# A change to a kernel

A Trainium2 kernel in raw Bass. Each change is traced through the code before it is run; then its result is given, and at the end why.

## The inputs

From the reference program:

~~~python
kernel_name = 'mk_decoder_postln_d1_seqx_r8_62f0ae'
~~~

The reference program's inputs, by name, type and shape:

~~~text
x: float32 [2, 256, 128]
ctx_1024: float32 [2, 512, 128]
L0_attn_w_qkv: float32 [384, 128]
L0_attn_w_out: float32 [128, 128]
L0_attn_q_norm_w: float32 [8]
L0_attn_k_norm_w: float32 [8]
L0_xattn_Wq_c: float32 [128, 128]
L0_xattn_bq_c: float32 [128]
L0_xattn_Wk_s: float32 [128, 128]
L0_xattn_bk_s: float32 [128]
L0_xattn_Wv_s: float32 [128, 128]
L0_xattn_bv_s: float32 [128]
L0_xattn_Wq_s: float32 [128, 128]
L0_xattn_bq_s: float32 [128]
L0_xattn_Wk_c: float32 [128, 128]
L0_xattn_bk_c: float32 [128]
L0_xattn_Wv_c: float32 [128, 128]
L0_xattn_bv_c: float32 [128]
L0_xattn_Wg: float32 [128, 256]
L0_xattn_bg: float32 [128]
L0_ffn_router_scale: float32 [128]
L0_ffn_router_w: float32 [128, 8]
L0_ffn_gating_w: float32 [8, 2, 256, 128]
L0_ffn_linear_w: float32 [8, 256, 128]
L0_ffn_per_expert_scale: float32 [8]
~~~

## The kernel

This version passes the check below. Parts that the changes do not touch are left out, as marked.

~~~python
from contextlib import ExitStack
import concourse.bass as bass
from concourse import mybir
F32 = mybir.dt.float32
BF16 = mybir.dt.bfloat16
U16 = mybir.dt.uint16
U32 = mybir.dt.uint32
ALU = mybir.AluOpType
ACT = mybir.ActivationFunctionType
AX = mybir.AxisListType
P = 128
B, T, C = 2, 256, 128
H, D = 16, 8
L = 512
E, HID = 8, 256
N = B * T
NT = N // P
HT = HID // P
M = B * H
BLOCKS = 3
PIECES = 3
LOWEST = -1e30
Q_PIECE = (0, 1, 2, 0, 1, 0)
K_PIECE = (0, 0, 0, 1, 1, 2)
CF = {"ident": (0, 128), "cos": (128, 384), "sin": (384, 640), "mean8": (640, 768), "pair": (768, 832)}
CB = {"ident": (0, 128), "mask": (128, 256), "sel_expert": (256, 256 + E * P)}
WX = ["Wq_c", "Wk_s", "Wv_s", "Wq_s", "Wk_c", "Wv_c", "Wg_c", "Wg_s"]
SM = {"bq_c": 0, "bk_s": 1, "bv_s": 2, "bq_s": 3, "bk_c": 4, "bv_c": 5, "bg": 6, "q_norm": 7, "k_norm": 8,
      "router_scale": 9, "router_w": 10, "expert_scale": 18}
SMW = 26
def post_norm_decoder(nc, xT, x_tok, ctxT, w_qkv, w_out, w_x, small, gating, linear, const_f, const_b, out):
    ctx = ExitStack()
    def sb(name, shape, dt=F32):
        return ctx.enter_context(nc.sbuf_tensor(name, shape, dt))
    def sem(name):
        return ctx.enter_context(nc.semaphore(name))
    with ctx:
# ... lines 38 to 50 left out
        warm = sb("warm", [P, 512], BF16)
        def constf(name):
            return cf[:, CF[name][0]:CF[name][1]]
        def constb(name, rows=P):
            return cb[0:rows, CB[name][0]:CB[name][1]]
        def wx(name):
            return wx_s[:, WX.index(name), :]
        def smcol(name, n=1):
            return sm_s[:, SM[name]:SM[name] + n]
        ident = constf("ident")
        identb = constb("ident")
        sel_expert = constb("sel_expert", PIECES * E).rearrange("r (e m) -> r e m", e=E)
        cos = constf("cos").rearrange("p (o t) -> p o t", o=1)
        sin = constf("sin").rearrange("p (o t) -> p o t", o=1)
        arena = sb("arena", [P, 7 * 2 * N])
        at = [0]
        def later(n):
            at[0] += n
            assert at[0] <= 7 * 2 * N
            return arena[:, at[0] - n:at[0]]
        def early(i):
            return arena[:, i * 2 * N:(i + 1) * 2 * N].rearrange("p (i n) -> p i n", i=2)
        sq, lnms, rstd, rot_c, rot_s, rot, qkn = (early(i) for i in range(7))
        res = sb("res", [P, 2, N])
        piece = sb("piece", [P, 2, PIECES, N], BF16)
        Q6 = sb("Q6", [P, H, N], BF16)
        K6 = sb("K6", [P, H // 2, N], BF16)
        V9 = sb("V9", [P, NT, H, D + 1])
        nmax = sb("nmax", [P, M, 2])
        probs = sb("probs", [P, 4, BLOCKS * P])
        probsT = sb("probsT", [P, 4, BLOCKS * P])
        rsum = sb("rsum", [P, B, 2, H])
        attn = sb("attn", [P, NT, H, D])
        attnT = sb("attnT", [P, N])
        qscale = sb("qscale", [P, 1])
        pre = sb("pre", [P, 3, NT, C])
        stats = sb("stats", [P, 3, NT, 6])
        mv = sb("mv", [P, 3, NT, 2])
        lnv = sb("lnv", [P, 3, NT])
# ... lines 90 to 98 left out
        QcT = sb("QcT", [P, N])
        KcT = sb("KcT", [P, N])
        Vc = sb("Vc", [P, NT, C])
        nm1 = sb("nm1", [P, NT])
        sum1 = sb("sum1", [P, NT])
        r1 = sb("r1", [P, NT])
        P1 = sb("P1", [P, B, 2, L])
        P1n = sb("P1n", [P, B, 2, L])
        P2 = sb("P2", [P, B, 4, T])
        gd = sb("gd", [P, B, T])
        mixT = sb("mixT", [P, B, T])
        PT1 = later(2048).rearrange("p (b k q) -> p b k q", b=B, k=4)
        nm2 = sb("nm2", [P, 8])
        sum2 = sb("sum2", [P, 8])
        r2 = sb("r2", [P, 8])
        pair_r = sb("pair_r", [P, 8, 64])
        PT2 = later(1024).rearrange("p (b k q) -> p b k q", b=B, k=2)
# ... lines 116 to 134 left out
        lower = sb("lower", [P, E, E])
# ... lines 136 to 146 left out
        psum = ctx.enter_context(nc.psum_tensor("psum", [P, 8, 512], F32))
        banks = [psum[:, i, :] for i in range(8)]
        XBANKS = ((6, 0, 1), (7, 2, 3))
        FBANKS = (4, 5, 0)
        SPREAD, DOWN = 6, (1, 2)
        def bk(b, i):
            return banks[XBANKS[b]["ABC".index(i)]]
        def score_bank(m):
            return banks[m % 4 if m < H else 2 + m % 2]
        def trans_bank(m):
            return banks[4 + m % 2]
        qs = nc.dram_tensor("q_pieces", [H, PIECES, D, N], BF16).ap()
        ks = nc.dram_tensor("k_rows", [H, len(K_PIECE), D, N], BF16).ap()
        names = """in_x in_wqkv in_small in_cf in_cb in_ctx in_wx in_xtok in_wout in_gat in_lin
            zeroed_q zeroed_k zeroed_v consts eps
            proj vproj sq_done ms_done rs_done rot_done qkn_done p0 p1 p2 r1d r2d q_saved k_saved q6_in k6_in vp_done
            ctx_mm ctx_ev s_done max_done exp_done t_mm t_done_v t_done_a pv_done attn_done attnT_mm attnT_done
            wout_done pre_done mv_done rsln_done xn_done x2n_done xt_mm xt_done x2t_mm x2t_done
            qkc_mm qkc_done vc_mm vc_done s1_mm nm1_done exp1_done p1n_done pt1_mm pt1_done
            s2_mm nm2_done exp2_done pair_done pt2_mm pt2_done c2s_mm s2c_mm c2s_done s2c_done gate_mm eg_done gate_read mix_done
            mix_mm rw_done v2_done rr2_done logit_mm logit_done ex_done comb_done combT_mm combT_done bc_mm x2c_done warm_ready
            gates_mm gl_done act_done out_mm y_ready stored chain_v chain_a chain_p""".split()
        S = {n: sem(n) for n in names}
        SCALE = float(D) ** -0.5
        XSCALE = float(C) ** -0.5
        def transposed(m):
            return (S["t_done_a"], m // 4 + 1) if m % 4 == 3 else (S["t_done_v"], m - m // 4 + 1)
        block = ctx.enter_context(nc.Block())
        @block.sync
        def _(sp):
# ... lines 177 to 186 left out
            for odd in range(2):
                src = qs.rearrange("(p o) n d t -> o (n d) p t", o=2)[odd]
                for at, n in q_rows:
                    r0 = 64 * odd + at * D
                    sp.dma_start(Q6[r0:r0 + n * D, odd:H:2, :], src[0:n * D]).then_inc(S["q6_in"], 16)
            sp.wait_ge(S["k6_in"], 2 * 16)
            sp.dma_start(x_s[:, :, :], x_tok).then_inc(S["in_xtok"], 16)
# ... lines 194 to 202 left out
        def _(pool):
            chain = [0]
            def link(ins):
                chain[0] += 1
                ins.then_inc(S["chain_p"], 1)
                pool.wait_ge(S["chain_p"], chain[0])
            nc.gpsimd.memset(eps_rms[:, :], 1e-6)
            nc.gpsimd.memset(eps_ln[:, :], 1e-5).then_inc(S["eps"], 1)
            nc.gpsimd.memset(K6[:, :, :].bitcast(U32), 0).then_inc(S["zeroed_k"], 1)
            nc.gpsimd.memset(V9[:, :, :, :], 1.0).then_inc(S["zeroed_v"], 1)
            link(nc.gpsimd.memset(lower[:, :, :], 0.0))
            nc.gpsimd.affine_select(out=lower[:, :, :], in_=lower[:, :, :], compare_op=ALU.is_ge, fill=1.0, base=0,
                                    pattern=[[-1, E], [1, E]], channel_multiplier=0).then_inc(S["consts"], 1)
            pool.wait_ge(S["p0"], 2)
            nc.gpsimd.tensor_tensor(res[:, 1, :], qkn[:, 1, :], piece[:, 1, 0, :], ALU.subtract).then_inc(S["r2d"], 1)
            pool.wait_ge(S["p1"], 2)
            pool.wait_ge(S["r2d"], 1)
            nc.gpsimd.tensor_tensor(piece[:, 1, 2, :], res[:, 1, :], piece[:, 1, 1, :], ALU.subtract).then_inc(S["r2d"], 1)
        @block.scalar
        def _(act):
            chain = [0]
            def link(ins):
                chain[0] += 1
                ins.then_inc(S["chain_a"], 1)
                act.wait_ge(S["chain_a"], chain[0])
            A = nc.scalar.activation
# ... lines 229 to 235 left out
            for i in range(2):
                act.wait_ge(S["proj"], 1 + 2 * i)
                A(sq[:, i, :], banks[2 * i], ACT.Square).then_inc(S["sq_done"], 1)
            for i in range(2):
                act.wait_ge(S["ms_done"], i + 1)
                link(A(lnms[:, i, :], banks[5 + i], ACT.Ln, bias=eps_rms[:, :]))
                A(rstd[:, i, :], lnms[:, i, :], ACT.Exp, scale=-0.5).then_inc(S["rs_done"], 1)
            act.wait_ge(S["qkn_done"], 1)
            A(piece[:, 0, 0, :], qkn[:, 0, :], ACT.Copy).then_inc(S["p0"], 1)
            act.wait_ge(S["qkn_done"], 2)
            A(piece[:, 1, 0, :], qkn[:, 1, :], ACT.Copy).then_inc(S["p0"], 1)
            def save_k(n):
                for row, p in enumerate(K_PIECE):
                    if p == n:
                        act.dma_start(ks[:, row], piece[:, 1, n, :]).then_inc(S["k_saved"], 16)
# ... lines 251 to 262 left out
            for odd in range(2):
                src = ks.rearrange("(p o) n d t -> o (n d) p t", o=2)[odd]
                act.dma_start(K6[64 * odd:64 * odd + len(K_PIECE) * D, :, :], src).then_inc(S["k6_in"], 16)
            act.wait_ge(S["ctx_mm"], 1)
            A(KsT[:, 0, :], banks[0], ACT.Identity, bias=smcol("bk_s")).then_inc(S["ctx_ev"], 1)
            act.wait_ge(S["ctx_mm"], 2)
            A(KsT[:, 1, :], banks[1], ACT.Identity, bias=smcol("bk_s")).then_inc(S["ctx_ev"], 1)
            act.wait_ge(S["ctx_mm"], 5)
            A(Vs[:, 0:4, :], banks[4].rearrange("p (t c) -> p t c", t=4), ACT.Copy).then_inc(S["ctx_ev"], 1)
            act.wait_ge(S["ctx_mm"], 6)
            A(Vs[:, 4:8, :], banks[5].rearrange("p (t c) -> p t c", t=4), ACT.Copy).then_inc(S["ctx_ev"], 1)
            def exps(m):
                act.wait_ge(S["max_done"], m + 1)
                if m >= 4:
                    act.wait_ge(S["t_mm"], m - 3)
                A(probs[:, m % 4, 0:T], score_bank(m)[:, 0:T], ACT.Exp, bias=nmax[:, m, 1:2])
                A(probs[:, m % 4, T:T + P], score_bank(m)[:, T:T + P], ACT.Exp, bias=nmax[:, m, 0:1]).then_inc(S["exp_done"], 1)
            def trans_out(m):
                act.wait_ge(S["t_mm"], m + 1)
                if m >= 4:
                    act.wait_ge(S["pv_done"], m - 3)
                A(probsT[:, m % 4, :], trans_bank(m)[:, 0:BLOCKS * P], ACT.Copy).then_inc(S["t_done_a"], 1)
            def heads(first, last):
                for m in range(first, last):
                    if m < M:
                        exps(m)
                    if m >= 2 and (m - 2) % 4 == 3:
                        trans_out(m - 2)
            def rs_norm(i, b):
                act.wait_ge(S["mv_done"], 2 * i + b + 1)
                link(A(lnv[:, i, 2 * b:2 * b + 2], mv[:, i, 2 * b:2 * b + 2, 1], ACT.Ln, bias=eps_ln[:, :]))
                A(rs_ln[:, i, 2 * b:2 * b + 2], lnv[:, i, 2 * b:2 * b + 2], ACT.Exp, scale=-0.5).then_inc(S["rsln_done"], 1)
            def v_out(b):
                act.wait_ge(S["vc_mm"], b + 1)
                A(Vc[:, 2 * b:2 * b + 2, :], bk(b, "B")[:, 0:T].rearrange("p (t c) -> p t c", t=2), ACT.Copy).then_inc(S["vc_done"], 1)
            def exp1(b):
                for t in (2 * b, 2 * b + 1):
                    act.wait_ge(S["nm1_done"], t + 1)
                    A(P1[:, b, t % 2, :], bk(b, "CB"[t % 2]), ACT.Exp, bias=nm1[:, t:t + 1], accum_out=sum1[:, t:t + 1]).then_inc(S["exp1_done"], 1)
            def exp2(b, half):
                for s in (2 * half, 2 * half + 1):
                    t = 4 * b + s
                    act.wait_ge(S["nm2_done"], 2 * b + half + 1)
                    A(P2[:, b, s, :], bk(b, "AC"[s // 2])[:, (s % 2) * T:(s % 2 + 1) * T], ACT.Exp, bias=nm2[:, t:t + 1],
                      accum_out=sum2[:, t:t + 1]).then_inc(S["exp2_done"], 1)
            def pt1_out(b):
                for t in (2 * b, 2 * b + 1):
                    act.wait_ge(S["pt1_mm"], t + 1)
                    A(PT1[:, b, :, (t % 2) * P:(t % 2 + 1) * P], bk(b, "BA"[t % 2]).rearrange("p (k q) -> p k q", k=4),
                      ACT.Copy).then_inc(S["pt1_done"], 1)
            def gate_exp(b):
                act.wait_ge(S["gate_mm"], b + 1)
                A(eg[:, b * T:(b + 1) * T], bk(b, "C")[:, 0:T], ACT.Exp, scale=-1.0, bias=nbg[:, :]).then_inc(S["eg_done"], 1)
            def c2s_out(b):
                act.wait_ge(S["c2s_mm"], b + 1)
                A(c2s[:, b * T:(b + 1) * T], bk(b, "B")[:, 0:T], ACT.Identity, bias=smcol("bv_s")).then_inc(S["c2s_done"], 1)
            def rms2(b):
                t2 = slice(2 * b, 2 * b + 2)
                act.wait_ge(S["v2_done"], b + 1)
                link(A(lnms2[:, t2], ms2[:, t2], ACT.Ln, bias=eps_rms[:, :]))
                A(rr2[:, t2], lnms2[:, t2], ACT.Exp, scale=-0.5).then_inc(S["rr2_done"], 1)
            def route(b):
                act.wait_ge(S["logit_done"], b + 1)
                A(ex[:, 2 * b:2 * b + 2, :], shift[:, 2 * b:2 * b + 2, :], ACT.Exp).then_inc(S["ex_done"], 1)
            def gelus(n):
                act.wait_ge(S["gates_mm"], n + 1)
                if n >= 4:
                    act.wait_ge(S["act_done"], n - 3)
                A(gl[:, n % 4, :], banks[FBANKS[n % 3]][:, 0:T], ACT.Gelu_apprx_tanh).then_inc(S["gl_done"], 1)
            heads(0, 21)
            rs_norm(0, 0)
            heads(21, 24)
            v_out(0)
            heads(24, 26)
            exp1(0)
            heads(26, 27)
            exp2(0, 0)
            heads(27, 28)
            exp2(0, 1)
            heads(28, 29)
            pt1_out(0)
            heads(29, M + 2)
            c2s_out(0)
            rs_norm(0, 1)
            gate_exp(0)
            v_out(1)
            rs_norm(1, 0)
            exp1(1)
            rms2(0)
            exp2(1, 0)
# ... lines 353 to 371 left out
        def _(dve):
            chain = [0]
            def link(ins):
                chain[0] += 1
                ins.then_inc(S["chain_v"], 1)
                dve.wait_ge(S["chain_v"], chain[0])
            V = nc.vector
            V.memset(warm[:, :], 0.0).then_inc(S["warm_ready"], 1)
            V.memset(Q6[:, :, :].bitcast(U32), 0).then_inc(S["zeroed_q"], 1)
            dve.wait_ge(S["in_small"], 16)
            V.tensor_scalar(nbg[:, :], smcol("bg"), -1.0, None, ALU.mult)
            link(V.tensor_scalar(qscale[:, :], smcol("q_norm"), SCALE, None, ALU.mult))
            V.tensor_scalar(rw[:, :], smcol("router_w", E), smcol("router_scale"), XSCALE, ALU.mult, ALU.mult).then_inc(S["rw_done"], 1)
            dve.wait_ge(S["in_cf"], 16)
            for i in range(2):
# ... lines 387 to 392 left out
            for i, w in enumerate((qscale[:, :], smcol("k_norm"))):
                dve.wait_ge(S["rs_done"], i + 1)
                dve.wait_ge(S["rot_done"], i + 1)
                V.scalar_tensor_tensor(out=qkn[:, i, :], in0=rot[:, i, :], scalar=w, in1=rstd[:, i, :],
                                       op0=ALU.mult, op1=ALU.mult).then_inc(S["qkn_done"], 1)
            dve.wait_ge(S["p0"], 1)
            dve.wait_ge(S["qkn_done"], 1)
            V.tensor_tensor(res[:, 0, :], qkn[:, 0, :], piece[:, 0, 0, :], ALU.subtract).then_inc(S["r1d"], 1)
            dve.wait_ge(S["vproj"], 1)
            dve.wait_ge(S["zeroed_v"], 1)
            V.tensor_copy(V9[:, :, :, 0:D].rearrange("p t h d -> p (t h) d"),
                          banks[4].rearrange("p (n d) -> p n d", d=D)).then_inc(S["vp_done"], 1)
            dve.wait_ge(S["p1"], 1)
            dve.wait_ge(S["r1d"], 1)
            V.tensor_tensor(piece[:, 0, 2, :], res[:, 0, :], piece[:, 0, 1, :], ALU.subtract).then_inc(S["p2"], 1)
            for b in range(B):
                dve.wait_ge(S["ctx_mm"], 3 + b)
                V.tensor_scalar(QsT[:, b, :], banks[2 + b], smcol("bq_s"), XSCALE, ALU.add, ALU.mult).then_inc(S["ctx_ev"], 1)
            def maxes(m):
                dve.wait_ge(S["s_done"], m + 1)
                V.tensor_reduce(nmax[:, m, 1:2], score_bank(m)[:, 0:T], AX.X, ALU.max, negate=True)
                V.tensor_reduce(nmax[:, m, 0:1], score_bank(m)[:, T:T + P], AX.X, ALU.max, negate=True).then_inc(S["max_done"], 1)
            def trans_out(m):
                dve.wait_ge(S["t_mm"], m + 1)
                if m >= 4:
                    dve.wait_ge(S["pv_done"], m - 3)
                V.tensor_copy(probsT[:, m % 4, :], trans_bank(m)[:, 0:BLOCKS * P]).then_inc(S["t_done_v"], 1)
            def heads(first, last):
                for m in range(first, last):
                    if m < M:
                        maxes(m)
                    if m >= 2 and (m - 2) % 4 != 3:
                        trans_out(m - 2)
            def attn_norm(b):
                dve.wait_ge(S["pv_done"], H * (b + 1))
                acc = banks[6 + b][:, 0:2 * H * (D + 1)].rearrange("p (n d) -> p n d", d=D + 1)
                r = rsum[:, b, :, :].rearrange("p t (h o) -> p (t h) o", o=1)
                link(V.reciprocal(r, acc[:, :, D:D + 1]))
                V.tensor_tensor(attn[:, 2 * b:2 * b + 2, :, :].rearrange("p t h d -> p (t h) d"), acc[:, :, 0:D],
                                r.broadcast_to([P, 2 * H, D]), ALU.mult).then_inc(S["attn_done"], 1)
            def attnT_out(b):
                dve.wait_ge(S["attnT_mm"], b + 1)
                V.tensor_copy(attnT[:, b * T:(b + 1) * T], bk(b, "B")[:, 0:T]).then_inc(S["attnT_done"], 1)
            def norm_in(i, b, psum, other, mm, count):
                t2 = slice(2 * b, 2 * b + 2)
                dve.wait_ge(S[mm], count)
                link(V.tensor_tensor(pre[:, i, t2, :], psum, other[:, t2, :], ALU.add))
                for t in (2 * b, 2 * b + 1):
                    ins = V.bn_stats(stats[:, i, t, :], pre[:, i, t, :])
                link(ins)
                for t in (2 * b, 2 * b + 1):
                    ins = V.bn_aggr(mv[:, i, t, :], stats[:, i, t, :])
                ins.then_inc(S["mv_done"], 1)
            def norm_out(i, b, dst, done):
                dve.wait_ge(S["rsln_done"], 2 * i + b + 1)
                dve.wait_ge(S["mv_done"], 2 * i + b + 1)
                for t in (2 * b, 2 * b + 1):
                    V.tensor_scalar(dst[:, t, :], pre[:, i, t, :], mv[:, i, t, 0:1], rs_ln[:, i, t:t + 1],
                                    ALU.subtract, ALU.mult).then_inc(S[done], 1)
            def v2(b):
                t2 = slice(2 * b, 2 * b + 2)
                dve.wait_ge(S["rsln_done"], 2 + b + 1)
                link(V.tensor_tensor(lnms2b[:, t2], mv[:, 1, t2, 1], rs_ln[:, 1, t2], ALU.mult))
                V.tensor_tensor(ms2[:, t2], lnms2b[:, t2], rs_ln[:, 1, t2], ALU.mult).then_inc(S["v2_done"], 1)
            def xT_out(i, b):
                dst = (x1T, x2T)[i]
                dve.wait_ge(S[("xt_mm", "x2t_mm")[i]], b + 1)
                V.tensor_copy(dst[:, b * T:(b + 1) * T], bk(b, "A")[:, 0:T]).then_inc(S[("xt_done", "x2t_done")[i]], 1)
            def qk_out(b):
                dve.wait_ge(S["qkc_mm"], b + 1)
                c = slice(b * T, (b + 1) * T)
                V.tensor_scalar(QcT[:, c], bk(b, "A")[:, 0:T], smcol("bq_c"), XSCALE, ALU.add, ALU.mult)
                V.tensor_scalar(KcT[:, c], bk(b, "A")[:, T:2 * T], smcol("bk_c"), None, ALU.add).then_inc(S["qkc_done"], 1)
            def max1(b):
                for t in (2 * b, 2 * b + 1):
                    dve.wait_ge(S["s1_mm"], t + 1)
                    V.tensor_reduce(nm1[:, t:t + 1], bk(b, "CB"[t % 2]), AX.X, ALU.max, negate=True).then_inc(S["nm1_done"], 1)
            def max2(b, s):
                dve.wait_ge(S["s2_mm"], 2 * b + s + 1)
                V.tensor_reduce(nm2[:, 4 * b + 2 * s:4 * b + 2 * s + 2], bk(b, "AC"[s]).rearrange("p (h k) -> p h k", h=2),
                                AX.X, ALU.max, negate=True).then_inc(S["nm2_done"], 1)
            def p1_norm(b):
                for t in (2 * b, 2 * b + 1):
                    dve.wait_ge(S["exp1_done"], t + 1)
                    link(V.reciprocal(r1[:, t:t + 1], sum1[:, t:t + 1]))
                    V.tensor_scalar(P1n[:, b, t % 2, :], P1[:, b, t % 2, :], r1[:, t:t + 1], None, ALU.mult).then_inc(S["p1n_done"], 1)
            def pairs(b):
                dve.wait_ge(S["exp2_done"], 4 * (b + 1))
                link(V.reciprocal(r2[:, 4 * b:4 * b + 4], sum2[:, 4 * b:4 * b + 4]))
                for s in range(4):
                    t = 4 * b + s
                    ins = V.tensor_scalar(pair_r[:, t, :], constf("pair"), r2[:, t:t + 1], None, ALU.mult)
                ins.then_inc(S["pair_done"], 1)
            def pt2_out(b):
                dve.wait_ge(S["pt2_mm"], b + 1)
                V.tensor_copy(PT2[:, b, :, :], bk(b, "C").rearrange("p (k q) -> p k q", k=2)).then_inc(S["pt2_done"], 1)
            def s2c_out(b):
                c = slice(b * T, (b + 1) * T)
                dve.wait_ge(S["s2c_mm"], b + 1)
                V.tensor_scalar(s2c[:, c], bk(b, "A")[:, 0:T], smcol("bv_c"), None, ALU.add).then_inc(S["s2c_done"], 1)
                dve.wait_ge(S["s2c_done"], b + 1)
                dve.wait_ge(S["c2s_done"], b + 1)
                link(V.tensor_tensor(diff[:, c], c2s[:, c], s2c[:, c], ALU.subtract))
            def mix(b):
                c = slice(b * T, (b + 1) * T)
                dve.wait_ge(S["eg_done"], b + 1)
                link(V.tensor_scalar(eg1[:, c], eg[:, c], 1.0, None, ALU.add))
                link(V.reciprocal(gate[:, c], eg1[:, c]))
                link(V.tensor_tensor(gd[:, b, :], gate[:, c], diff[:, c], ALU.mult))
                V.tensor_tensor(mixT[:, b, :], gd[:, b, :], s2c[:, c], ALU.add).then_inc(S["mix_done"], 1)
            def logits(b):
                t2 = slice(2 * b, 2 * b + 2)
# ... lines 505 to 527 left out
                def wide(ap):
                    return ap.rearrange("p (t o) -> p t o", o=1).broadcast_to([P, 2, E])
# ... lines 530 to 541 left out
            def combT_out(b):
                dve.wait_ge(S["combT_mm"], b + 1)
                V.tensor_copy(combT[:, b * T:(b + 1) * T], bk(b, "B").bitcast(BF16)[0:PIECES * E, 0:T]).then_inc(S["combT_done"], 1)
            pairview = lambda ap: ap[:, 0:T].rearrange("p (t c) -> p t c", t=2)
            def norm1_in(b):
                dve.wait_ge(S["in_xtok"], 16)
                norm_in(0, b, pairview(bk(b, "A")), x_s, "wout_done", b + 1)
            def norm2_in(b):
                norm_in(1, b, pairview(bk(b, "B")), x1, "mix_mm", b + 1)
            def norm3_in(b):
                norm_in(2, b, pairview(banks[DOWN[b]]), x2, "out_mm", E * HT * (b + 1))
            def scaled(m):
                b, e = m // E, m % E
                dve.wait_ge(S["bc_mm"], m + 1)
                dve.wait_ge(S["x2t_done"], b + 1)
                V.tensor_tensor(x2c[:, b, e, :], x2T[:, b * T:(b + 1) * T], banks[SPREAD][:, 0:T], ALU.mult).then_inc(S["x2c_done"], 1)
            def acts_of(n):
                dve.wait_ge(S["gl_done"], n + 1)
                if n >= 4:
                    dve.wait_ge(S["out_mm"], n - 3)
                V.tensor_tensor(acts[:, n % 4, :], banks[FBANKS[n % 3]][:, T:2 * T], gl[:, n % 4, :], ALU.mult).then_inc(S["act_done"], 1)
            def x1_out(b):
                norm_out(0, b, x1, "xn_done")
            def x2_out(b):
                norm_out(1, b, x2, "x2n_done")
            def y_out(b):
                norm_out(2, b, y_s, "y_ready")
            heads(0, 19)
            attn_norm(0)
            heads(19, 20)
            attnT_out(0)
            heads(20, 21)
            norm1_in(0)
            heads(21, 22)
            x1_out(0)
            heads(22, 23)
            xT_out(0, 0)
# ... lines 579 to 588 left out
            pairs(0)
            heads(28, 29)
            pt2_out(0)
            heads(29, M + 2)
            s2c_out(0)
            attn_norm(1)
            attnT_out(1)
            norm1_in(1)
            mix(0)
            x1_out(1)
            norm2_in(0)
            xT_out(0, 1)
            qk_out(1)
# ... lines 602 to 636 left out
        def _(pe):
            def mm(out, lhsT, rhs, start=True, stop=True, **kw):
                return nc.tensor.matmul(out, lhsT, rhs, start=start, stop=stop, **kw)
            pe.wait_ge(S["warm_ready"], 1)
# ... lines 641 to 644 left out
            for i in range(4):
                mm(banks[i], wqkv_s[:, i, :], xT_s[:, :]).then_inc(S["proj"], 1)
            for t in range(NT):
                ins = mm(banks[4][:, t * P:(t + 1) * P], xT_s[:, t * P:(t + 1) * P], wqkv_s[:, 4, :])
            ins.then_inc(S["vproj"], 1)
            pe.wait_ge(S["in_cf"], 16)
            for i in range(2):
                pe.wait_ge(S["sq_done"], i + 1)
                mm(banks[5 + i], constf("mean8"), sq[:, i, :]).then_inc(S["ms_done"], 1)
            pe.wait_ge(S["in_ctx"], 16)
            pe.wait_ge(S["in_wx"], 16)
            pe.wait_ge(S["rot_done"], 2)
            for j, w in enumerate(("Wk_s", "Wq_s")):
                for b in range(B):
                    mm(banks[2 * j + b], wx(w), ctxT_s[:, b * L:(b + 1) * L]).then_inc(S["ctx_mm"], 1)
            pe.wait_ge(S["vp_done"], 1)
            pe.wait_ge(S["rs_done"], 1)
            for b in range(B):
                for t in range(4):
                    k = 4 * b + t
                    ins = mm(banks[4 + b][:, t * P:(t + 1) * P], ctxT_s[:, k * P:(k + 1) * P], wx("Wv_s"))
                ins.then_inc(S["ctx_mm"], 1)
            mask = constb("mask").rearrange("p (o k) -> p o k", o=1).broadcast_to([P, 2, P])
            pe.wait_ge(S["in_cb"], 16)
            pe.wait_ge(S["q6_in"], 6 * 16)
            pe.wait_ge(S["k6_in"], 2 * 16)
            pe.wait_ge(S["ctx_ev"], 6)
            def scores(m):
                b, h = m // H, m % H
                if m >= H:
                    pe.wait_ge(S["exp_done"], m - 1)
                elif m >= 4:
                    pe.wait_ge(S["exp_done"], m - 3)
                o = score_bank(m)
                q0 = b * T
                mm(o[:, P:3 * P].rearrange("p (n k) -> p n k", n=2), identb, mask, stop=False, skip_group_check=True)
                mm(o[:, 0:T], Q6[:, h, q0 + P:q0 + T], K6[:, h // 2, q0:q0 + T], start=False, stop=False, skip_group_check=True)
                mm(o[:, T:T + P], Q6[:, h, q0:q0 + P], K6[:, h // 2, q0:q0 + P], start=False,
                   skip_group_check=True).then_inc(S["s_done"], 1)
            def transposes(m):
                pe.wait_ge(S["exp_done"], m + 1)
                if m >= 2:
                    pe.wait_ge(*transposed(m - 2))
                for i in range(BLOCKS):
                    ins = nc.tensor.transpose(trans_bank(m)[:, i * P:(i + 1) * P], probs[:, m % 4, i * P:(i + 1) * P], ident)
                ins.then_inc(S["t_mm"], 1)
            def values(m):
                b, h = m // H, m % H
                pe.wait_ge(*transposed(m))
                acc = banks[6 + b][:, 0:2 * H * (D + 1)].rearrange("p (t h d) -> p t h d", t=2, h=H)
                mm(acc[:, 1, h, :], probsT[:, m % 4, 0:P], V9[:, 2 * b, h, :], stop=False)
                mm(acc[:, 1, h, :], probsT[:, m % 4, P:2 * P], V9[:, 2 * b + 1, h, :], start=False)
                mm(acc[:, 0, h, :], probsT[:, m % 4, 2 * P:3 * P], V9[:, 2 * b, h, :]).then_inc(S["pv_done"], 1)
            def heads(first, last):
                for m in range(first, last):
                    if m < M:
                        scores(m)
                    if 2 <= m < M + 2:
                        transposes(m - 2)
                    if m >= 3:
                        values(m - 3)
            def attn_t(b):
                pe.wait_ge(S["attn_done"], b + 1)
                pe.wait_ge(S["exp_done"], H * (b + 1))
                for t in range(2):
                    ins = nc.tensor.transpose(bk(b, "B")[:, t * P:(t + 1) * P],
                                              attn[:, 2 * b + t, :, :].rearrange("p h d -> p (h d)"), ident)
                ins.then_inc(S["attnT_mm"], 1)
            def attn_out(b):
                pe.wait_ge(S["in_wout"], 16)
                pe.wait_ge(S["attnT_done"], b + 1)
                for t in (2 * b, 2 * b + 1):
                    ins = mm(bk(b, "A")[:, (t % 2) * P:(t % 2 + 1) * P], attnT[:, t * P:(t + 1) * P], wout_s[:, :])
                ins.then_inc(S["wout_done"], 1)
            def x_t(i, b):
                src = (x1, x2)[i]
                pe.wait_ge(S[("xn_done", "x2n_done")[i]], 2 * (b + 1))
                for t in (2 * b, 2 * b + 1):
                    ins = nc.tensor.transpose(bk(b, "A")[:, (t % 2) * P:(t % 2 + 1) * P], src[:, t, :], ident)
                ins.then_inc(S[("xt_mm", "x2t_mm")[i]], 1)
            def qk_char(b):
                c = slice(b * T, (b + 1) * T)
                pe.wait_ge(S["xt_done"], b + 1)
                mm(bk(b, "A")[:, 0:T], wx("Wq_c"), x1T[:, c])
                mm(bk(b, "A")[:, T:2 * T], wx("Wk_c"), x1T[:, c]).then_inc(S["qkc_mm"], 1)
            def v_char(b):
                for t in (2 * b, 2 * b + 1):
                    ins = mm(bk(b, "B")[:, (t % 2) * P:(t % 2 + 1) * P], x1T[:, t * P:(t + 1) * P], wx("Wv_c"))
                ins.then_inc(S["vc_mm"], 1)
            def s1(b):
                pe.wait_ge(S["qkc_done"], b + 1)
                for t in (2 * b, 2 * b + 1):
                    if t % 2:
                        pe.wait_ge(S["vc_done"], b + 1)
                    mm(bk(b, "CB"[t % 2]), QcT[:, t * P:(t + 1) * P], KsT[:, b, :]).then_inc(S["s1_mm"], 1)
            def s2(b, half):
                if half:
                    pe.wait_ge(S["exp1_done"], 2 * b + 1)
                for s in (2 * half, 2 * half + 1):
                    ins = mm(bk(b, "AC"[half])[:, (s % 2) * T:(s % 2 + 1) * T], QsT[:, b, s * P:(s + 1) * P], KcT[:, b * T:(b + 1) * T])
                ins.then_inc(S["s2_mm"], 1)
            def pt1(b, q):
                t = 2 * b + q
                pe.wait_ge(S["p1n_done"], t + 1)
                pe.wait_ge(*((S["exp1_done"], 2 * b + 2) if q == 0 else (S["exp2_done"], 4 * b + 2)))
                for k in range(4):
                    ins = nc.tensor.transpose(bk(b, "BA"[q])[:, k * P:(k + 1) * P], P1n[:, b, q, k * P:(k + 1) * P], ident)
                ins.then_inc(S["pt1_mm"], 1)
            def pt2(b):
                pe.wait_ge(S["pair_done"], b + 1)
                for k in range(2):
                    for s in range(4):
                        o = k * T + s * 64
                        ins = mm(bk(b, "C")[:, o:o + 64], P2[:, b, s, k * P:(k + 1) * P], pair_r[:, 4 * b + s, :])
                ins.then_inc(S["pt2_mm"], 1)
            def c2s_mm(b):
                pe.wait_ge(S["pt1_done"], 2 * (b + 1))
                for k in range(4):
                    ins = mm(bk(b, "B")[:, 0:T], Vs[:, 4 * b + k, :], PT1[:, b, k, :], start=(k == 0), stop=(k == 3))
                ins.then_inc(S["c2s_mm"], 1)
            def s2c_mm(b):
                pe.wait_ge(S["pt1_done"], 2 * (b + 1))
                pe.wait_ge(S["pt2_done"], b + 1)
                for k in range(2):
                    ins = mm(bk(b, "A")[:, 0:T], Vc[:, 2 * b + k, :], PT2[:, b, k, :], start=(k == 0), stop=(k == 1))
                ins.then_inc(S["s2c_mm"], 1)
            def gate_mm(b):
                c = slice(b * T, (b + 1) * T)
                pe.wait_ge(S["c2s_done"], b + 1)
                mm(bk(b, "C")[:, 0:T], wx("Wg_c"), c2s[:, c], stop=False)
                pe.wait_ge(S["s2c_done"], b + 1)
                mm(bk(b, "C")[:, 0:T], wx("Wg_s"), s2c[:, c], start=False).then_inc(S["gate_mm"], 1)
            def mix_t(b):
                pe.wait_ge(S["mix_done"], b + 1)
                for t in range(2):
                    ins = nc.tensor.transpose(bk(b, "B")[:, t * P:(t + 1) * P], mixT[:, b, t * P:(t + 1) * P], ident)
                ins.then_inc(S["mix_mm"], 1)
            def logit_mm(b):
                pe.wait_ge(S["rw_done"], 1)
                pe.wait_ge(S["x2t_done"], b + 1)
                for t in (2 * b, 2 * b + 1):
                    ins = mm(bk(b, "C")[:, (t % 2) * E:(t % 2 + 1) * E], x2T[:, t * P:(t + 1) * P], rw[:, :])
                ins.then_inc(S["logit_mm"], 1)
            def comb_t(b):
                pe.wait_ge(S["comb_done"], b + 1)
                for t in (2 * b, 2 * b + 1):
                    ins = nc.tensor.transpose(bk(b, "B").bitcast(BF16)[0:PIECES * E, (t % 2) * P:(t % 2 + 1) * P],
                                              combp[:, t, :, :].rearrange("p n e -> p (n e)"), identb)
                ins.then_inc(S["combT_mm"], 1)
            def spread(m):
                b, e = m // E, m % E
                pe.wait_ge(S["combT_done"], b + 1)
                if m >= 1:
                    pe.wait_ge(S["x2c_done"], m)
                mm(banks[SPREAD][:, 0:T], sel_expert[:, e, :], combT[:, b * T:(b + 1) * T]).then_inc(S["bc_mm"], 1)
            def gates(n):
                b, e, ht = n // (E * HT), n // HT % E, n % HT
                if n == 0:
                    pe.wait_ge(S["t_done_v"], M - M // 4)
                    pe.wait_ge(S["t_done_a"], M // 4)
                    pe.wait_ge(S["in_gat"], 32)
                pe.wait_ge(S["x2t_done"], b + 1)
                if n >= 3:
                    pe.wait_ge(S["act_done"], n - 2)
                mm(banks[FBANKS[n % 3]][:, 0:T], gat_s[:, e, 0, ht, :], x2T[:, b * T:(b + 1) * T])
                pe.wait_ge(S["x2c_done"], b * E + e + 1)
                mm(banks[FBANKS[n % 3]][:, T:2 * T], gat_s[:, e, 1, ht, :], x2c[:, b, e, :]).then_inc(S["gates_mm"], 1)
            def down(n):
                b, e, ht = n // (E * HT), n // HT % E, n % HT
                i = n % (E * HT)
                if n == 0:
                    pe.wait_ge(S["in_lin"], 16)
                pe.wait_ge(S["act_done"], n + 1)
                for t in range(2):
                    ins = mm(banks[DOWN[b]][:, t * P:(t + 1) * P], acts[:, n % 4, t * P:(t + 1) * P], lin_s[:, e, ht, :],
                             start=(i == 0 and t == 0), stop=(i == E * HT - 1), skip_group_check=True)
                ins.then_inc(S["out_mm"], 1)
            heads(0, 19)
            attn_t(0)
            heads(19, 20)
            attn_out(0)
            heads(20, 22)
            x_t(0, 0)
            heads(22, 23)
            qk_char(0)
# ... lines 830 to 841 left out
            heads(28, 29)
            c2s_mm(0)
            heads(29, 30)
            s2c_mm(0)
            heads(30, M + 3)
            gate_mm(0)
            attn_t(1)
            attn_out(1)
            mix_t(0)
            x_t(0, 1)
            qk_char(1)
            v_char(1)
            s1(1)
# ... lines 855 to 884 left out
def _constants():
    import numpy as np
    def bf16_bits(a):
        return (np.ascontiguousarray(a, np.float32).view(np.uint32) >> 16).astype(np.uint16)
    ident = np.eye(P, dtype=np.float32)
    half = D // 2
# ... lines 891 to 893 left out
    cos = np.tile(np.concatenate([c, c]), (H, 1))
    sin = np.tile(np.concatenate([-s, s]), (H, 1))
# ... lines 896 to 900 left out
    mask = np.where(i[:, None] < i[None, :], lowest, np.float32(0))
# ... lines 902 to 906 left out
def kernel(**inputs):
# ... lines 908 to 915 left out
    def cols(m):
        return m.reshape(P, C).T
# ... lines 918 to 920 left out
    small += [np.tile(a["L0_attn_q_norm_w"], H)[:, None], np.tile(a["L0_attn_k_norm_w"], H)[:, None]]
# ... lines 922 to 939 left out
    args = [nc.dram_tensor(k, v.shape, mb.dt.from_np(v.dtype), kind="ExternalInput").ap() for k, v in arrays.items()]
    out = nc.dram_tensor("out", (P, NT, C), mb.dt.float32, kind="ExternalOutput").ap()
# ... lines 942 to 946 left out
~~~

## The check

Each version is built for the chip and then run in the instruction-level simulator with its race detector on. The run must end, and the outputs must be finite and agree with the reference within bounds. A version can fail by a data race, a semaphore race, a deadlock, NaN or inf, wrong values, a read of memory that it has not written, or a refusal by the build. The simulator fills memory that was never written with NaN and refuses most reads of bytes that still belong to an earlier tile. The race detector takes semaphore waits and drains, with what follows from them, as order. Queue order serves between TensorE's matmuls and transposes, except in the row-tile case below; on another engine it does not order a compute instruction's write after an earlier compute instruction's read, whatever the distance. It also counts as data races, when nothing orders them, two engines on one PSUM bank and 32-partition quadrant, reads included; two matmuls from different row tiles of one tiling mode into one bank and quadrant; and two Pool instructions in which different Q7 cores both read or both write the same 16 partitions, the cores being counted from each operand's start partition. A wait on an engine's compute instruction covers its earlier compute instructions. Most reads of SBUF or PSUM bytes last written under another tensor's name are refused, padding included.

## Change 1, to the kernel above

~~~diff
--- before.py
+++ after.py
@@ -57,6 +57,8 @@
             return wx_s[:, WX.index(name), :]
         def smcol(name, n=1):
             return sm_s[:, SM[name]:SM[name] + n]
+        def diagonal(flat, at):
+            return bass.AP(flat.tensor, flat.offset + at, [list(flat.ap[0]), [P + D, H // 2], [1, D]])
         ident = constf("ident")
         identb = constb("ident")
         sel_expert = constb("sel_expert", PIECES * E).rearrange("r (e m) -> r e m", e=E)
@@ -75,12 +77,12 @@
         piece = sb("piece", [P, 2, PIECES, N], BF16)
         Q6 = sb("Q6", [P, H, N], BF16)
         K6 = sb("K6", [P, H // 2, N], BF16)
-        V9 = sb("V9", [P, NT, H, D + 1])
+        VP = sb("VP", [P, NT, H, P])
         nmax = sb("nmax", [P, M, 2])
         probs = sb("probs", [P, 4, BLOCKS * P])
         probsT = sb("probsT", [P, 4, BLOCKS * P])
-        rsum = sb("rsum", [P, B, 2, H])
-        attn = sb("attn", [P, NT, H, D])
+        lnsum = sb("lnsum", [P, B, T])
+        rsum = sb("rsum", [P, B, T])
         attnT = sb("attnT", [P, N])
         qscale = sb("qscale", [P, 1])
         pre = sb("pre", [P, 3, NT, C])
@@ -102,11 +104,11 @@
         nm1 = sb("nm1", [P, NT])
         sum1 = sb("sum1", [P, NT])
         r1 = sb("r1", [P, NT])
-        P1 = sb("P1", [P, B, 2, L])
-        P1n = sb("P1n", [P, B, 2, L])
-        P2 = sb("P2", [P, B, 4, T])
-        gd = sb("gd", [P, B, T])
-        mixT = sb("mixT", [P, B, T])
+        after = VP[:, :, :, :].rearrange("p (b t) h c -> p b (t h c)", b=B)
+        P1 = after[:, :, 0:2 * L].rearrange("p b (t k) -> p b t k", t=2)
+        P2 = after[:, :, 2 * L:4 * L].rearrange("p b (t k) -> p b t k", t=4)
+        gd = after[:, :, 4 * L:4 * L + T]
+        mixT = after[:, :, 4 * L + T:4 * L + 2 * T]
         PT1 = later(2048).rearrange("p (b k q) -> p b k q", b=B, k=4)
         nm2 = sb("nm2", [P, 8])
         sum2 = sb("sum2", [P, 8])
@@ -160,7 +162,7 @@
         names = """in_x in_wqkv in_small in_cf in_cb in_ctx in_wx in_xtok in_wout in_gat in_lin
             zeroed_q zeroed_k zeroed_v consts eps
             proj vproj sq_done ms_done rs_done rot_done qkn_done p0 p1 p2 r1d r2d q_saved k_saved q6_in k6_in vp_done
-            ctx_mm ctx_ev s_done max_done exp_done t_mm t_done_v t_done_a pv_done attn_done attnT_mm attnT_done
+            ctx_mm ctx_ev s_done max_done exp_done t_mm t_done_v t_done_a pv_done rsum_done attn_done
             wout_done pre_done mv_done rsln_done xn_done x2n_done xt_mm xt_done x2t_mm x2t_done
             qkc_mm qkc_done vc_mm vc_done s1_mm nm1_done exp1_done p1n_done pt1_mm pt1_done
             s2_mm nm2_done exp2_done pair_done pt2_mm pt2_done c2s_mm s2c_mm c2s_done s2c_done gate_mm eg_done gate_read mix_done
@@ -209,7 +211,13 @@
             nc.gpsimd.memset(eps_rms[:, :], 1e-6)
             nc.gpsimd.memset(eps_ln[:, :], 1e-5).then_inc(S["eps"], 1)
             nc.gpsimd.memset(K6[:, :, :].bitcast(U32), 0).then_inc(S["zeroed_k"], 1)
-            nc.gpsimd.memset(V9[:, :, :, :], 1.0).then_inc(S["zeroed_v"], 1)
+            nc.gpsimd.memset(VP[:, 0:2, :, :], 0.0)
+            link(nc.gpsimd.memset(VP[:, 2:4, :, :], 0.0))
+            for half in range(2):
+                for t in range(NT):
+                    ones = VP[:, t, half * (H // 2):(half + 1) * (H // 2), :].rearrange("p h c -> p (h c)")
+                    last = nc.gpsimd.memset(diagonal(ones, 64 * (1 - half)), 1.0)
+            last.then_inc(S["zeroed_v"], 1)
             link(nc.gpsimd.memset(lower[:, :, :], 0.0))
             nc.gpsimd.affine_select(out=lower[:, :, :], in_=lower[:, :, :], compare_op=ALU.is_ge, fill=1.0, base=0,
                                     pattern=[[-1, E], [1, E]], channel_multiplier=0).then_inc(S["consts"], 1)
@@ -275,8 +283,8 @@
                 act.wait_ge(S["max_done"], m + 1)
                 if m >= 4:
                     act.wait_ge(S["t_mm"], m - 3)
-                A(probs[:, m % 4, 0:T], score_bank(m)[:, 0:T], ACT.Exp, bias=nmax[:, m, 1:2])
-                A(probs[:, m % 4, T:T + P], score_bank(m)[:, T:T + P], ACT.Exp, bias=nmax[:, m, 0:1]).then_inc(S["exp_done"], 1)
+                A(probs[:, m % 4, 0:P], score_bank(m)[:, 0:P], ACT.Exp, bias=nmax[:, m, 0:1])
+                A(probs[:, m % 4, P:3 * P], score_bank(m)[:, P:3 * P], ACT.Exp, bias=nmax[:, m, 1:2]).then_inc(S["exp_done"], 1)
             def trans_out(m):
                 act.wait_ge(S["t_mm"], m + 1)
                 if m >= 4:
@@ -288,6 +296,11 @@
                         exps(m)
                     if m >= 2 and (m - 2) % 4 == 3:
                         trans_out(m - 2)
+            def sums(b):
+                act.wait_ge(S["pv_done"], H * (b + 1))
+                A(lnsum[0:64, b, :], banks[6 + b][64:128, 0:T], ACT.Ln)
+                link(A(lnsum[64:128, b, :], banks[6 + b][0:64, T:2 * T], ACT.Ln))
+                A(rsum[:, b, :], lnsum[:, b, :], ACT.Exp, scale=-1.0).then_inc(S["rsum_done"], 1)
             def rs_norm(i, b):
                 act.wait_ge(S["mv_done"], 2 * i + b + 1)
                 link(A(lnv[:, i, 2 * b:2 * b + 2], mv[:, i, 2 * b:2 * b + 2, 1], ACT.Ln, bias=eps_ln[:, :]))
@@ -297,6 +310,8 @@
                 A(Vc[:, 2 * b:2 * b + 2, :], bk(b, "B")[:, 0:T].rearrange("p (t c) -> p t c", t=2), ACT.Copy).then_inc(S["vc_done"], 1)
             def exp1(b):
                 for t in (2 * b, 2 * b + 1):
+                    if t == 2:
+                        act.wait_ge(S["pv_done"], M)
                     act.wait_ge(S["nm1_done"], t + 1)
                     A(P1[:, b, t % 2, :], bk(b, "CB"[t % 2]), ACT.Exp, bias=nm1[:, t:t + 1], accum_out=sum1[:, t:t + 1]).then_inc(S["exp1_done"], 1)
             def exp2(b, half):
@@ -329,7 +344,9 @@
                 if n >= 4:
                     act.wait_ge(S["act_done"], n - 3)
                 A(gl[:, n % 4, :], banks[FBANKS[n % 3]][:, 0:T], ACT.Gelu_apprx_tanh).then_inc(S["gl_done"], 1)
-            heads(0, 21)
+            heads(0, 19)
+            sums(0)
+            heads(19, 21)
             rs_norm(0, 0)
             heads(21, 24)
             v_out(0)
@@ -343,6 +360,7 @@
             pt1_out(0)
             heads(29, M + 2)
             c2s_out(0)
+            sums(1)
             rs_norm(0, 1)
             gate_exp(0)
             v_out(1)
@@ -400,8 +418,12 @@
             V.tensor_tensor(res[:, 0, :], qkn[:, 0, :], piece[:, 0, 0, :], ALU.subtract).then_inc(S["r1d"], 1)
             dve.wait_ge(S["vproj"], 1)
             dve.wait_ge(S["zeroed_v"], 1)
-            V.tensor_copy(V9[:, :, :, 0:D].rearrange("p t h d -> p (t h) d"),
-                          banks[4].rearrange("p (n d) -> p n d", d=D)).then_inc(S["vp_done"], 1)
+            for half in range(2):
+                for t in range(NT):
+                    own = VP[:, t, half * (H // 2):(half + 1) * (H // 2), :].rearrange("p h c -> p (h c)")
+                    src = banks[4][:, t * P + half * 64:t * P + half * 64 + 64].rearrange("p (h d) -> p h d", d=D)
+                    ins = V.tensor_copy(diagonal(own, 64 * half), src)
+            ins.then_inc(S["vp_done"], 1)
             dve.wait_ge(S["p1"], 1)
             dve.wait_ge(S["r1d"], 1)
             V.tensor_tensor(piece[:, 0, 2, :], res[:, 0, :], piece[:, 0, 1, :], ALU.subtract).then_inc(S["p2"], 1)
@@ -410,8 +432,8 @@
                 V.tensor_scalar(QsT[:, b, :], banks[2 + b], smcol("bq_s"), XSCALE, ALU.add, ALU.mult).then_inc(S["ctx_ev"], 1)
             def maxes(m):
                 dve.wait_ge(S["s_done"], m + 1)
-                V.tensor_reduce(nmax[:, m, 1:2], score_bank(m)[:, 0:T], AX.X, ALU.max, negate=True)
-                V.tensor_reduce(nmax[:, m, 0:1], score_bank(m)[:, T:T + P], AX.X, ALU.max, negate=True).then_inc(S["max_done"], 1)
+                V.tensor_reduce(nmax[:, m, 0:1], score_bank(m)[:, 0:P], AX.X, ALU.max, negate=True)
+                V.tensor_reduce(nmax[:, m, 1:2], score_bank(m)[:, P:3 * P], AX.X, ALU.max, negate=True).then_inc(S["max_done"], 1)
             def trans_out(m):
                 dve.wait_ge(S["t_mm"], m + 1)
                 if m >= 4:
@@ -424,15 +446,10 @@
                     if m >= 2 and (m - 2) % 4 != 3:
                         trans_out(m - 2)
             def attn_norm(b):
-                dve.wait_ge(S["pv_done"], H * (b + 1))
-                acc = banks[6 + b][:, 0:2 * H * (D + 1)].rearrange("p (n d) -> p n d", d=D + 1)
-                r = rsum[:, b, :, :].rearrange("p t (h o) -> p (t h) o", o=1)
-                link(V.reciprocal(r, acc[:, :, D:D + 1]))
-                V.tensor_tensor(attn[:, 2 * b:2 * b + 2, :, :].rearrange("p t h d -> p (t h) d"), acc[:, :, 0:D],
-                                r.broadcast_to([P, 2 * H, D]), ALU.mult).then_inc(S["attn_done"], 1)
-            def attnT_out(b):
-                dve.wait_ge(S["attnT_mm"], b + 1)
-                V.tensor_copy(attnT[:, b * T:(b + 1) * T], bk(b, "B")[:, 0:T]).then_inc(S["attnT_done"], 1)
+                dve.wait_ge(S["rsum_done"], b + 1)
+                c = slice(b * T, (b + 1) * T)
+                V.tensor_tensor(attnT[0:64, c], banks[6 + b][0:64, 0:T], rsum[0:64, b, :], ALU.mult)
+                V.tensor_tensor(attnT[64:128, c], banks[6 + b][64:128, T:2 * T], rsum[64:128, b, :], ALU.mult).then_inc(S["attn_done"], 1)
             def norm_in(i, b, psum, other, mm, count):
                 t2 = slice(2 * b, 2 * b + 2)
                 dve.wait_ge(S[mm], count)
@@ -475,7 +492,7 @@
                 for t in (2 * b, 2 * b + 1):
                     dve.wait_ge(S["exp1_done"], t + 1)
                     link(V.reciprocal(r1[:, t:t + 1], sum1[:, t:t + 1]))
-                    V.tensor_scalar(P1n[:, b, t % 2, :], P1[:, b, t % 2, :], r1[:, t:t + 1], None, ALU.mult).then_inc(S["p1n_done"], 1)
+                    V.tensor_scalar(P1[:, b, t % 2, :], P1[:, b, t % 2, :], r1[:, t:t + 1], None, ALU.mult).then_inc(S["p1n_done"], 1)
             def pairs(b):
                 dve.wait_ge(S["exp2_done"], 4 * (b + 1))
                 link(V.reciprocal(r2[:, 4 * b:4 * b + 4], sum2[:, 4 * b:4 * b + 4]))
@@ -569,7 +586,6 @@
             heads(0, 19)
             attn_norm(0)
             heads(19, 20)
-            attnT_out(0)
             heads(20, 21)
             norm1_in(0)
             heads(21, 22)
@@ -592,7 +608,6 @@
             heads(29, M + 2)
             s2c_out(0)
             attn_norm(1)
-            attnT_out(1)
             norm1_in(1)
             mix(0)
             x1_out(1)
@@ -664,6 +679,8 @@
                     k = 4 * b + t
                     ins = mm(banks[4 + b][:, t * P:(t + 1) * P], ctxT_s[:, k * P:(k + 1) * P], wx("Wv_s"))
                 ins.then_inc(S["ctx_mm"], 1)
+            for _ in range(36):
+                mm(banks[7], warm[:, 0:P], warm[:, :])
             mask = constb("mask").rearrange("p (o k) -> p o k", o=1).broadcast_to([P, 2, P])
             pe.wait_ge(S["in_cb"], 16)
             pe.wait_ge(S["q6_in"], 6 * 16)
@@ -677,9 +694,10 @@
                     pe.wait_ge(S["exp_done"], m - 3)
                 o = score_bank(m)
                 q0 = b * T
-                mm(o[:, P:3 * P].rearrange("p (n k) -> p n k", n=2), identb, mask, stop=False, skip_group_check=True)
-                mm(o[:, 0:T], Q6[:, h, q0 + P:q0 + T], K6[:, h // 2, q0:q0 + T], start=False, stop=False, skip_group_check=True)
-                mm(o[:, T:T + P], Q6[:, h, q0:q0 + P], K6[:, h // 2, q0:q0 + P], start=False,
+                diag = o[:, 0:4 * P].rearrange("p (n k) -> p n k", n=2)[:, :, 0:P]
+                mm(diag, identb, mask, stop=False, skip_group_check=True)
+                mm(o[:, P:3 * P], Q6[:, h, q0 + P:q0 + T], K6[:, h // 2, q0:q0 + T], start=False, stop=False, skip_group_check=True)
+                mm(o[:, 0:P], Q6[:, h, q0:q0 + P], K6[:, h // 2, q0:q0 + P], start=False,
                    skip_group_check=True).then_inc(S["s_done"], 1)
             def transposes(m):
                 pe.wait_ge(S["exp_done"], m + 1)
@@ -691,10 +709,10 @@
             def values(m):
                 b, h = m // H, m % H
                 pe.wait_ge(*transposed(m))
-                acc = banks[6 + b][:, 0:2 * H * (D + 1)].rearrange("p (t h d) -> p t h d", t=2, h=H)
-                mm(acc[:, 1, h, :], probsT[:, m % 4, 0:P], V9[:, 2 * b, h, :], stop=False)
-                mm(acc[:, 1, h, :], probsT[:, m % 4, P:2 * P], V9[:, 2 * b + 1, h, :], start=False)
-                mm(acc[:, 0, h, :], probsT[:, m % 4, 2 * P:3 * P], V9[:, 2 * b, h, :]).then_inc(S["pv_done"], 1)
+                acc = banks[6 + b][:, (h // 8) * T:(h // 8 + 1) * T]
+                mm(acc, VP[:, 2 * b, h, :], probsT[:, m % 4, 0:T], start=(h % 8 == 0), stop=False, skip_group_check=True)
+                mm(acc[:, P:T], VP[:, 2 * b + 1, h, :], probsT[:, m % 4, T:T + P], start=False, stop=(h % 8 == 7),
+                   skip_group_check=True).then_inc(S["pv_done"], 1)
             def heads(first, last):
                 for m in range(first, last):
                     if m < M:
@@ -703,16 +721,9 @@
                         transposes(m - 2)
                     if m >= 3:
                         values(m - 3)
-            def attn_t(b):
-                pe.wait_ge(S["attn_done"], b + 1)
-                pe.wait_ge(S["exp_done"], H * (b + 1))
-                for t in range(2):
-                    ins = nc.tensor.transpose(bk(b, "B")[:, t * P:(t + 1) * P],
-                                              attn[:, 2 * b + t, :, :].rearrange("p h d -> p (h d)"), ident)
-                ins.then_inc(S["attnT_mm"], 1)
             def attn_out(b):
                 pe.wait_ge(S["in_wout"], 16)
-                pe.wait_ge(S["attnT_done"], b + 1)
+                pe.wait_ge(S["attn_done"], b + 1)
                 for t in (2 * b, 2 * b + 1):
                     ins = mm(bk(b, "A")[:, (t % 2) * P:(t % 2 + 1) * P], attnT[:, t * P:(t + 1) * P], wout_s[:, :])
                 ins.then_inc(S["wout_done"], 1)
@@ -748,7 +759,7 @@
                 pe.wait_ge(S["p1n_done"], t + 1)
                 pe.wait_ge(*((S["exp1_done"], 2 * b + 2) if q == 0 else (S["exp2_done"], 4 * b + 2)))
                 for k in range(4):
-                    ins = nc.tensor.transpose(bk(b, "BA"[q])[:, k * P:(k + 1) * P], P1n[:, b, q, k * P:(k + 1) * P], ident)
+                    ins = nc.tensor.transpose(bk(b, "BA"[q])[:, k * P:(k + 1) * P], P1[:, b, q, k * P:(k + 1) * P], ident)
                 ins.then_inc(S["pt1_mm"], 1)
             def pt2(b):
                 pe.wait_ge(S["pair_done"], b + 1)
@@ -820,7 +831,6 @@
                              start=(i == 0 and t == 0), stop=(i == E * HT - 1), skip_group_check=True)
                 ins.then_inc(S["out_mm"], 1)
             heads(0, 19)
-            attn_t(0)
             heads(19, 20)
             attn_out(0)
             heads(20, 22)
@@ -845,7 +855,6 @@
             s2c_mm(0)
             heads(30, M + 3)
             gate_mm(0)
-            attn_t(1)
             attn_out(1)
             mix_t(0)
             x_t(0, 1)
~~~

### Trace

1. Hunks in order.
- `diagonal(flat, at)`: a hand-built pattern, steps [136, 8] and [1, 8].
- `V9` becomes `VP` [P,4,16,128]; `rsum` becomes [P,2,256]; `lnsum` is new; `attn` goes.
- `P1`, `P2`, `gd`, `mixT` become views of `VP`; `P1n` goes.
- Semaphores: `attnT_mm`, `attnT_done` out; `rsum_done` in.
- Pool: zeros in `VP`, then ones on diagonals.
- ACT: `exps` reordered, `sums` new, a `pv_done` wait in `exp1`, new calls.
- DVE: V copies, `maxes`, `attn_norm`, in-place `p1_norm`; `attnT_out` gone.
- PE: 36 warm matmuls into bank 7; new `scores` layout, `values`, `attn_out` wait; `attn_t` gone; `pt1` reads `P1`.

2. `diagonal` bounds. The flat view is `VP[:, t, 8 heads, :]`, 1024 wide. With `at` = 64 the last element is 64 + 7·136 + 7 = 1023; with 0 it is 959. Dim 0 is the tensor's own partition step, as the Trainium skill's SBUF page demands, and later steps stay inside the row. For head h = 8·half + j, V lands at columns 64·half + 8j = 8h and ones at 64·(1−half) + 8j. The two sets are disjoint, and the rest is zero.

3. Initialising `VP`. The first zero memset is unlinked; `link` on the second waits for `chain_p` 1, which covers the first. The ones follow, all disjoint, from partition 0, so each core keeps its own partitions. `last` raises `zeroed_v`; DVE waits for it, then does eight copies [P,8,8] from `banks[4]` at t·128 + half·64, which is channel 8h + d of token tile t. `vp_done` is on the eighth and covers all. PE waits for `vp_done` 1 before rewriting bank 4 and before any `values`. So every byte of `VP` is written under that name before it is read.

4. Scores. `diag` picks columns 0:128 and 256:384 out of 512. The mask matmul with start clears the bank's bits and sets those columns. The second matmul writes 128:384: columns 128:256 have clear bits and overwrite, 256:384 add the mask. The third adds into 0:128. That is query tile 0 against keys 0, then tile 1 against keys 0 and 1, with the causal mask on each diagonal block. `maxes` gives slot 0 to 0:P and slot 1 to P:3P, and `exps` uses the same slots. The transposes then yield probsT: 0:256 = keys 0 against all 256 queries, 256:384 = keys 1 against tile 1.

5. `values`. h=0: start over columns 0:256 of bank 6+b, then `acc[:, P:T]` accumulates 128:256. h=1..7 add. h=8 starts on 256:512 and clears the whole bank's bits; does that damage heads 0..7? Only bits are cleared, and no matmul later adds to 0:256 in this group. At h=15 both halves are complete. Columns 0:256 hold outputs on partitions 0:64 and sums on 64:128; columns 256:512 the reverse. Zero columns add exact zeros to finite probabilities.

6. `sums` and `attn_norm`. `lnsum[0:64]` takes partitions 64:128 of 0:T, and `lnsum[64:128]` takes 0:64 of T:2T, so the denominators line up with the outputs. Each sum is about 1 or more, because each row's maximum was subtracted, so Ln is finite. The link after the second Ln covers the first, and Exp with scale −1 gives the reciprocal. ScalarE may read PSUM. The DVE products have one PSUM and one SBUF input on the same start partition. `attnT` partition 8h + d matches what the removed transpose made.

7. Bank 6 ordering. Last PE write: values(15), raising `pv_done` to 16. ACT waits for 16, reads, and raises `rsum_done`; DVE waits for it, reads the bank, and its second product raises `attn_done`; `attn_out(0)` waits for 1 and then writes bank 6. No two engines meet there. values(16) onward use bank 7. For b=1 the same chain runs at 32, 2 and 2.

8. Waits lost with `attn_t` and `attnT_out`. `exp_done` ≥ 16(b+1) protected banks 0 and 2. For b=0, scores(19) waits for `exp_done` 18, beyond m=13, the last user of banks 0 and 1. For b=1, transposes(31) waits for `exp_done` 32 before `attn_out(1)` and `v_char(1)`. `exp_done` implies `max_done`, so the DVE reads are covered as well. Stronger waits remain on the queue.

9. Reuse of `VP`. Batch b's 4096 floats are tiles 2b and 2b+1: P1 0:1024, P2 1024:2048, gd 2048:2304, mixT 2304:2560. Could ACT overwrite V while PE reads it? `exp1(0)` follows `sums(0)`, which waited for `pv_done` 16, and values(16..31) read only tiles 2 and 3. `exp1(1)` waits for 32. DVE's `gd` and `mixT` for batch b come after its wait for `rsum_done` b+1, which follows the same `pv_done`. The views belong to one tensor, so naming is no problem.

10. In-place `p1_norm`: input and output coincide exactly, after `exp1_done`. `pt1` waits for `p1n_done`, and P1 is not written again. Closed.

11. Warm matmuls: `warm` is set before `warm_ready`, which PE waited for. No printed engine but PE touches bank 7 before `sums(1)`; values(16) starts it afresh.

12. Deadlock. ACT `heads(0, 19)` needs `max_done` 19 and trans_out up to 15; DVE's `heads(0, 19)` supplies the maxima before `attn_norm`. PE's iteration 18 runs values(15) once `t_done_a` is 4, which ACT gives at its iteration 17. For b=1, ACT reaches `sums(1)` after `c2s_out(0)`, fed by `c2s_mm(0)` at PE's 28. DVE `s2c_out(0)` follows all its heads, and PE's values(31) needs only those. `gate_mm(0)` needs `c2s_done` and `s2c_done`, both issued before `sums(1)` and `attn_norm(1)`. No cycle.

13. Space. Removed: V9 2304, old rsum 256, attn 2048, P1, P1n and P2 8192 each, gd and mixT 2048 each: 33280 bytes. Added: 32768 + 2048 + 2048 = 36864. Growth is 3584 bytes. The total cannot be formed, as many allocations are left out.

14. Weighing. No printed line yields a race, a wrong index or a cycle. The riskiest new access is ACT writing P1 over VP; `act.wait_ge(S["pv_done"], H * (b + 1))` in `sums`, with the `M` wait in `exp1`, closes it. What remains open is the unseen space total. The forecast is a pass.

Verdict before the run: it passes the check (chance of passing: 84 in 100).

### Result

The version passed the check.

## Why change 1 passed

A near version failed with a data race:

~~~text
RaceCondition: Single-core race (core 0)
READ(lower) without proper synchronization with prior op WRITE(lower) which is Pool instruction #18, but this READ is only synchronized with Pool instructions through #9.
Prior Instruction I-97 :  PL Memset out=[dt.float32@lower_set:[[64, 128], [1, 64]]] mode=Const constant=0  update:S[chain_p]++1
Current Instruction I-99 :  PL TensorScalarAffineSelect out=[dt.float32@lower_set:[[64, 128], [1, 64]]] in=[R[Pool_val_1065353216_100], dt.float32@lower_set:[[64, 128], [1, 64]]] base=0 pattern=[[-1, 8], [1, 8]] channel_multiplier=0 compare_op=AluOpType.is_ge fill_value=nan  update:S[consts]++1
~~~

From that version to this one:

~~~diff
--- before.py
+++ after.py
@@ -213,6 +213,5 @@
             nc.gpsimd.memset(K6[:, :, :].bitcast(U32), 0).then_inc(S["zeroed_k"], 1)
             nc.gpsimd.memset(VP[:, 0:2, :, :], 0.0)
-            nc.gpsimd.memset(VP[:, 2:4, :, :], 0.0).then_inc(S["chain_p"], 1)
-            pool.wait_ge(S["chain_p"], 1)
+            link(nc.gpsimd.memset(VP[:, 2:4, :, :], 0.0))
             for half in range(2):
                 for t in range(NT):
@@ -681,4 +680,6 @@
                     ins = mm(banks[4 + b][:, t * P:(t + 1) * P], ctxT_s[:, k * P:(k + 1) * P], wx("Wv_s"))
                 ins.then_inc(S["ctx_mm"], 1)
+            for _ in range(36):
+                mm(banks[7], warm[:, 0:P], warm[:, :])
             mask = constb("mask").rearrange("p (o k) -> p o k", o=1).broadcast_to([P, 2, P])
             pe.wait_ge(S["in_cb"], 16)
~~~

The delicate place is the Pool block's semaphore count. The change adds a second user of `chain_p` ahead of `link(nc.gpsimd.memset(lower[:, :, :], 0.0))`. Because the new memset goes through `link`, `chain[0] += 1` counts it. It waits for 1, and the `lower` memset then waits for 2, a value only that memset's completion can supply. `affine_select` therefore reads `lower` after the zeros.

The near version raised `chain_p` by hand and waited for a literal 1, leaving `chain[0]` at 0. The next `link` then counted to 1 and waited for `chain_p` 1, which the `VP` memset had already met. Nothing held `affine_select` back.

The message fits. The `lower` memset is Pool instruction #18, and the read is synchronized only through #9. Eight ones-memsets lie between the second `VP` memset and the `lower` memset, so #9 is that `VP` memset. The rule is the check's: semaphore waits and drains count as order, and Pool issue order alone did not cover this read.

The 36 matmuls in the same diff touch neither `lower` nor `chain_p`.

On a chip, not run: both instructions start at partition 0, so each core reads its own partitions. The Trainium skill's GPSIMD page names staleness only for a different core's writes.

The trace in hindsight. The forecast was right. One clause of step 12 is too narrow: values(31) does not need only DVE's heads, since it waits for `t_done_a` 8, which ACT raises in its iteration 33; that lies in `heads(29, M + 2)`, before `c2s_out(0)` and `sums(1)`, so the conclusion stands. The recounts hold: 1023 and 959 in step 2, bank 6 and `attn_done` 1 in step 7, 4096 floats a batch in step 9, 33280 against 36864 bytes in step 13.

The pass rests on steps 5, 7, 8 and 9. Step 3 settled the zeros before the ones with `chain_p` 1, but stopped before the next `link`. It never counted that the `lower` memset now waits for 2, which is where the near version broke.

Step 13 left the space total open because allocations are not printed; the pass settles it. Steps 8 and 11 kept to printed lines, with the calls between `qk_char(0)` and `heads(28, 29)` unseen; the pass settles those for the simulator.

To carry over. When a change adds an increment to a semaphore whose wait value comes from a counter in a helper such as `link`, recount every later wait on it. Check that each value needs the completion it is meant to cover and is not already met by the new increment.
